# A change to a kernel

A Trainium2 kernel in raw Bass for eight cores. Each change is traced through the code before it is run; then its result is given, and at the end why.

## The inputs

The reference program's inputs, by name, type and shape, before any split over the cores:

~~~text
L0_attn_x: float32 [32, 256, 128]
L0_attn_W_in: float32 [128, 512]
L0_attn_conv_w: float32 [256, 4]
L0_attn_conv_b: float32 [256]
L0_attn_W_x: float32 [256, 96]
L0_attn_W_dt: float32 [64, 256]
L0_attn_b_dt: float32 [256]
L0_attn_A_log: float32 [256, 16]
L0_attn_D: float32 [256]
L0_attn_W_out: float32 [256, 128]
L0_ffn_wqkv: float32 [2, 128, 1536]
L0_ffn_q_scale: float32 [2, 64]
L0_ffn_k_scale: float32 [2, 64]
L0_ffn_wo: float32 [2, 512, 128]
L0_ffn_ln_g: float32 [2, 128]
L0_ffn_ln_b: float32 [2, 128]
L0_ffn_w1: float32 [2, 128, 682]
L0_ffn_b1: float32 [2, 682]
L0_ffn_w2: float32 [2, 341, 128]
L0_ffn_b2: float32 [2, 128]
L0_c: float32 [32, 128]
L0_wmod: float32 [128, 768]
~~~

## The kernel

This version passes the check below. Parts that the changes do not touch are left out, as marked.

~~~python
import math
from contextlib import ExitStack
import numpy as np
from concourse import mybir
FP32 = mybir.dt.float32
BF16 = mybir.dt.bfloat16
FP32R = mybir.dt.float32r
ALU = mybir.AluOpType
ACT = mybir.ActivationFunctionType
AX = mybir.AxisListType
CORES = 8
ALL_BATCH, SEQ, DIM = 32, 256, 128
BATCH = ALL_BATCH // CORES
INNER = 256
HALVES = INNER // 128
STATE = 16
TAPS = 4
# ... lines 18 to 20 left out
DEPTH = 2
HEADS, DH = 8, 64
WINDOW = 64
QKV = HEADS * DH
HID = 341
HID_BLOCKS = [(0, 128), (128, 128), (256, HID - 256)]
TOK = 2 * SEQ
PAIRS = BATCH // 2
LAST = PAIRS - 1
# ... lines 30 to 37 left out
def shape_constants():
    ident = np.eye(128, dtype=np.float32)
    center = (ident - np.float32(1.0 / 128)).astype(np.float32)
# ... lines 41 to 45 left out
    half = np.arange(0, DH, 2, dtype=np.float32)
# ... lines 47 to 52 left out
    scale = (base[None, :] ** power[:, None]).astype(np.float32)
    scale = np.concatenate([scale, scale], -1)
    sign = np.where(np.arange(DH) < DH // 2, -1.0, 1.0).astype(np.float32)
    cos, sin = np.cos(freqs), np.sin(freqs) * sign
    rope = np.stack([cos * scale, sin * scale, cos / scale, sin / scale], 1).astype(np.float32)
    rope = rope.reshape(2, 128, 4, DH).transpose(1, 0, 2, 3)
# ... lines 59 to 63 left out
def after(eng, sem, count):
    if count > 0:
        eng.wait_ge(sem, count)
# ... lines 67 to 70 left out
def block_kernel(nc, a, out):
    ctx = ExitStack()
    with ctx:
# ... lines 74 to 77 left out
        ident = sb("ident", [128, 128])
        identb = sb("identb", [128, 128], BF16)
        center = sb("center", [128, 128])
# ... lines 81 to 83 left out
        tables = sb("tables", [128, DEPTH, 2, 4, DH])
        conv_w = sb("conv_w", [128, HALVES, TAPS])
        conv_b = sb("conv_b", [128, HALVES])
        b_dt = sb("b_dt", [128, HALVES])
        a_neg = sb("a_neg", [128, HALVES, STATE])
        skip_d = sb("skip_d", [128, HALVES])
        wqkv = [sb(f"wqkv{i}", [128, DEPTH, 3 * QKV], FP32R) for i in range(2)]
# ... lines 91 to 93 left out
        wqkv_whole = [sb(f"wqkv_whole{i}", [128, 3 * QKV]) for i in range(1, DEPTH)]
        w1_whole = [sb(f"w1_whole{i}", [128, 2 * HID]) for i in range(DEPTH)]
        w1 = [sb(f"w1_{i}", [128, DEPTH, 2 * HID], FP32R) for i in range(2)]
# ... lines 97 to 103 left out
        mod = sb("mod", [128, 6, BATCH])
        x1 = sb("x1", [128, BATCH * SEQ])
        xf = sb("xf", [128, BATCH * SEQ])
        hf = [sb(f"hf{i}", [128, BATCH * SEQ], FP32R) for i in range(2)]
        low_banks = [ctx.enter_context(nc.psum_tensor(f"bank{i}", [128, 512], FP32)) for i in range(2)]
        dbu = ctx.enter_context(nc.psum_tensor("dbu", [128, HALVES, TOK], FP32))
        high_banks = [ctx.enter_context(nc.psum_tensor(f"bank{i}", [128, 512], FP32)) for i in range(4, 8)]
        psum = low_banks + [dbu[:, k, :] for k in range(HALVES)] + high_banks
        s_ident, s_center, s_cond, s_wmod, s_win = [sem(f"s_{n}") for n in "ident center cond wmod win".split()]
        s_w = sem("s_w")
        s_late = sem("s_late")
        s_cast = sem("s_cast")
        s_made = sem("s_made")
        s_wqkv = sem("s_wqkv")
        s_mod = sem("s_mod")
        z_last = sem("z_last")
        s_hi, s_lo = sem("s_hi"), sem("s_lo")
        s_set_act = sem("s_set_act")
        s_set_dve = sem("s_set_dve")
        s_set_pool = sem("s_set_pool")
# ... lines 124 to 131 left out
        us = [msb(f"us{i}", [128, HALVES, TOK]) for i in range(2)]
        sr = [msb(f"sr{i}", [128, HALVES, TOK]) for i in range(2)]
        z = msb("z", [128, HALVES, TOK])
        sq2, rstd2 = msb("sq2", [128, TOK]), msb("rstd2", [128, TOK])
        w_out = msb("w_out", [128, HALVES, DIM])
        e_ctx = ExitStack()
        def esb(name, shape, dt=FP32):
            return e_ctx.enter_context(nc.sbuf_tensor(name, shape, dt))
        xin = [esb(f"xin{i}", [128, 4, DIM]) for i in range(PAIRS)]
        xs = esb("xs", [128, TOK])
        sq = esb("sq", [128, TOK])
        rstd = esb("rstd", [128, TOK])
        h_mod = esb("h_mod", [128, TOK])
        rope = esb("rope", [128, 2, 4, DH])
        qks = esb("qks", [128, DEPTH, 2, DH])
        cond = esb("cond", [BATCH, DIM])
        wmod = esb("wmod", [128, 6 * DIM])
        condT = esb("condT", [128, BATCH])
        gate_abs = esb("gate_abs", [128, 2, BATCH])
        gate_sign = esb("gate_sign", [128, 2, BATCH])
        w_in = esb("w_in", [128, 2 * INNER])
# ... lines 153 to 159 stand in the diff
        sp_abs = esb("sp_abs", [128, HALVES, TOK])
        sp_ln = esb("sp_ln", [128, HALVES, TOK])
        sel_row = esb("sel_row", [96, 32])
        parts, delta, du = [], [], []
# ... lines 164 to 169 left out
        dA = [esb(f"dA{i}", [128, HALVES, 2, SEQ]) for i in range(2)]
        hst = [esb(f"hst{i}", [128, HALVES, TOK]) for i in range(RING)]
        cs = [esb(f"cs{i}", [128, TOK]) for i in range(2)]
        WLOADS = [
            (conv_w[:, :, :], a["conv_w"].rearrange("(h p) k -> p h k", p=128)),
            (conv_b[:, :], a["conv_b"].rearrange("(h p) -> p h", p=128)),
            (w_x[:, :, :], a["W_x"].rearrange("(h p) k -> p h k", p=128)),
            (w_dt[:, :], a["W_dt"]),
            (b_dt[:, :], a["b_dt"].rearrange("(h p) -> p h", p=128)),
# ... lines 179 to 184 stand in the diff
            (qks[:, :, 0, :], a["q_scale"].partition_broadcast(128)),
            (qks[:, :, 1, :], a["k_scale"].partition_broadcast(128)),
            (w1_whole[0][:, :], a["w1"][0]),
            (wqkv_whole[1][:, :], a["wqkv"][1]),
# ... lines 189 to 197 left out
        for s in range(2):
            for layer in range(DEPTH):
                at = s * HID
                LATE_LOADS.append((b1[:, layer, s, 0:2],
                               a["b1"][layer, at:at + 256].rearrange("(j p) -> p j", p=128)))
                LATE_LOADS.append((b1[0:HID - 256, layer, s, 2:3],
                               a["b1"][layer, at + 256:at + HID].rearrange("(p j) -> p j", j=1)))
        ALL_W, ALL_LATE = 16 * len(WLOADS), 16 * len(LATE_LOADS)
# ... lines 206 to 215 stand in the diff
        (bcB_done, bcC_done, dA_done, dBu_done, scan_done, cs_done, hc_done,
         y_done, yd_done, z_done, out_done, xn_done, x1_done, cen2_done, sq2_done, var2_done,
         ln2_done, rstd2_done, hn2_done, xf_done) = [sem(n) for n in (
# ... lines 219 to 239 left out
        on = [asb(f"on{i}", [128, QKV]) for i in range(2)]
# ... lines 241 to 245 left out
        mid = [asb(f"mid{i}", [128, SEQ]) for i in range(3)]
# ... lines 247 to 258 left out
        (g_done, ge_done, mid_done_f, w2_done, xo_done, fo_done, fT_done, so_done) = [
            sem("f_" + n) for n in "g ge mid w2 xo fo fT so".split()]
        def tokens(buf, pair):
            return buf[:, pair * TOK:(pair + 1) * TOK]
        def rows_of(buf, e):
            at = (e % BATCH) * SEQ
# ... lines 265 to 267 left out
        def cols_of(pair, half):
            return slice(half * SEQ, (half + 1) * SEQ) if pair == 0 else slice(0, TOK)
        def seqs_of(pair, half):
# ... lines 271 to 276 stand in the diff
            return buf.rearrange("p (b s) -> p b s", s=SEQ)
        @block.sync
        def _(sp):
# ... lines 280 to 291 stand in the diff
                    sp.dma_start(dst, src).then_inc(s_w, 16)
                sp.dma_start(wqkv_whole[0][:, :], a["wqkv"][0]).then_inc(s_wqkv, 16)
                load_x(1, 1, slice(0, 4))
                for dst, src in LATE_LOADS:
                    sp.dma_start(dst, src).then_inc(s_late, 16)
            for u in range(FIRST_OUT, ITEMS):
                o = u - FIRST_OUT
                sp.wait_ge(so_done, o + 1)
                sp.dma_start(out_rows[o * SEQ:(o + 1) * SEQ, :].rearrange("(t p) d -> p t d", p=128),
                             so[o % 2][:, :, :]).then_inc(s_out[o % 2], 16)
            for par in range(2):
                sp.wait_ge(s_out[par], 16 * (BATCH // 2))
        @block.gpsimd
        def _(pool):
            pool.memset(mean_w[:, :], 1.0 / DIM)
            pool.memset(eps[:, :], EPS)
            pool.memset(rn_shift[:, :], 0.5 * SS_BITS * math.log(2.0))
            for k, scale in enumerate((QK_SCALE, 1.0)):
# ... lines 310 to 317 stand in the diff
            pool.wait_ge(s_center, 16)
            pool.wait_ge(s_set_pool, 3)
            for k in range(2):
                rows = slice(64 * k, 64 * k + 64)
                pool.tensor_copy(center_of[k][rows, :], center[rows, :]).then_inc(s_set_pool, 1)
            pool.wait_ge(s_set_pool, 5)
            pool.wait_ge(s_ident, 16)
            pool.tensor_copy(identb[:, :], ident[:, :])
            def head_delta(f, h, k):
                pool.wait_ge(pos_done[h], f * 2 + k + 1)
# ... lines 328 to 336 stand in the diff
            def mamba(pair):
                tail, head = pair > 0, pair < LAST
# ... lines 339 to 349 stand in the diff
                    if tail and n == 2:
# ... lines 351 to 365 stand in the diff
                        pool.memset(hT[k][n][:, 0:1].bitcast(FP32), 0.0)
                    pool.memset(vs[k][:, :, :, DH:DH + 1], 1.0).then_inc(s_set_pool, 1)
                pool.wait_ge(s_set_pool, 7)
            def shift_rest(e):
# ... lines 370 to 372 left out
                hi, lo = hT[e % 2]
# ... lines 374 to 421 left out
            for b in SLOTS:
# ... lines 423 to 427 left out
                if has(b + 1):
                    add_rotated(b + 1, 0, 0)
                    add_rotated(b + 1, 0, 1)
                    newton(b + 1, 0)
# ... lines 432 to 445 stand in the diff
            act.wait_ge(s_set_pool, 1)
            def state(pair, n):
# ... lines 448 to 457 left out
            def head_x(f, h):
# ... lines 459 to 462 left out
                act.activation(xs[:, c], head_banks(f, h)[0][:, c], ACT.Copy).then_inc(xs_done[h], 1)
            def head_square(f, h):
                c = cols_of(f, h)
                act.wait_ge(cen_done[h], f + 1)
                act.activation(sq[:, c], head_banks(f, h)[1][:, c], ACT.Square).then_inc(sq_done[h], 1)
            def head_rstd(f, h):
                c = cols_of(f, h)
                act.wait_ge(var_done[h], f + 1)
                after(act, hn_done[1], f)
# ... lines 472 to 493 stand in the diff
                    act.wait_ge(cv_done[h][k], f + 1)
                    after(act, yd_done, f - 1)
                    act.activation(seqs(us[f][:, k, cols_of(f, h)]), cv[:, k, seqs_of(f, h), :],
                                   ACT.Silu).then_inc(us_done[h], 1)
            def head_rank(f, h):
                bank, c = head_banks(f, h)[0], cols_of(f, h)
                act.wait_ge(xdbl_done[h], f + 1)
                after(act, dt_done[1], 2 * f)
                act.activation(dr[:, c], bank[0:RANK, c], ACT.Copy).then_inc(dr_done[h], 1)
                after(act, bcC_done, (f - 1) * STATE)
                act.activation(parts[f][0:32, c], bank[RANK:RANK + 2 * STATE, c], ACT.Copy).then_inc(hi_done[h], 1)
            def head_softplus(f, h, channels):
# ... lines 506 to 516 stand in the diff
                    act.wait_ge(abs_done[h], f * 2 + k + 1)
                    act.activation(sp_abs[:, k, c], sp_abs[:, k, c], ACT.Exp, scale=-1.0).then_inc(exp_done[h], 1)
                for k in channels:
                    act.wait_ge(exp_done[h], f * 2 + k + 1)
                    after(act, delta_done[1], f * 2)
                    act.activation(sp_ln[:, k, c], sp_abs[:, k, c], ACT.Ln, bias=1.0).then_inc(spl_done[h], 1)
            def tail_square(e):
                act.wait_ge(cen2_done, e + 1)
                after(act, xf_done, e)
                act.activation(sq2[:, :], tail_banks(e)[0][:, :], ACT.Square).then_inc(sq2_done, 1)
            def tail_rstd(e):
                act.wait_ge(var2_done, e + 1)
                after(act, hn2_done, e)
# ... lines 530 to 541 stand in the diff
                act.wait_ge(delta_done[1], pair * 2 + 2)
                after(act, delta_done[0], 2 if pair == 0 else 0)
                for n in range(STATE):
                    state(pair, n)
                    if head and n == 1:
                        head_x(pair + 1, 1)
                    if head and n == 2:
# ... lines 549 to 576 stand in the diff
                        squares(0, 0, 1)
            def squares(e, t, c):
# ... lines 579 to 581 left out
            def norms(e, t):
# ... lines 583 to 585 left out
                act.activation(ln_ss[t][:, :], ssm[t][:, :], ACT.Ln, scale=2.0 ** SS_BITS).then_inc(lss_done, 1)
                act.wait_ge(lss_done, k + 1)
                after(act, rn_done, k - 1)
                act.activation(rn_est[t][:, :], ln_ss[t][:, :], ACT.Exp, scale=-0.5,
                               bias=rn_shift[:, 0:1]).then_inc(est_done, 1)
# ... lines 591 to 607 left out
            def exps(e, t, hp):
# ... lines 609 to 611 left out
                for k in range(4):
                    h = 2 * k + hp
                    last = act.activation(pr[hp][:, k, :], sc[hp][:, k * 128:(k + 1) * 128], ACT.Exp,
                                          scale=rn[e % 2][t][:, h:h + 1], bias=nb[hp][:, k:k + 1])
# ... lines 616 to 631 left out
            def gelu_rows(u, j):
# ... lines 633 to 636 left out
                act.activation(ge[k % 2][0:m, :], front[j % 2][0:m, 0:SEQ], ACT.Gelu,
                               bias=b1[0:m, u // BATCH, 1, j:j + 1]).then_inc(ge_done, 1)
            def keep_out(u):
# ... lines 640 to 642 left out
                act.activation(so[o % 2][:, :, :], front[1][:, 0:SEQ].rearrange("p (t d) -> p t d", t=2),
                               ACT.Copy).then_inc(so_done, 1)
# ... lines 645 to 648 left out
            for h in range(2):
                head_rstd(0, h)
# ... lines 651 to 670 stand in the diff
            act.wait_ge(s_set_pool, 7)
            squares(0, 1, 0)
# ... lines 673 to 736 left out
        def _(dve):
            half = DH // 2
            def scalar_of(k, pair, j):
                return mod[:, k, pair * 2 + j:pair * 2 + j + 1]
            def head_norm(f, h):
                c = cols_of(f, h)
# ... lines 743 to 748 stand in the diff
                    c = slice(j * SEQ, (j + 1) * SEQ)
# ... lines 750 to 774 stand in the diff
                dve.wait_ge(us_done[h], f * 2 + 2)
                dve.tensor_tensor(du[f][:, :, c], delta[f][:, :, c], us[f][:, :, c],
                                  ALU.mult).then_inc(du_done[h], 1)
            def state(pair, n):
# ... lines 779 to 781 left out
                dve.tensor_tensor(dbu[:, :, :], du[pair][:, :, :],
                                  bB[:, :].unsqueeze(1).broadcast_to([128, HALVES, TOK]),
                                  ALU.mult).then_inc(dBu_done, 1)
# ... lines 785 to 799 left out
            def tail_gate(e):
# ... lines 801 to 806 left out
                if e == LAST:
                    dve.wait_ge(yd_done, e + 1)
                    dve.tensor_tensor(z[:, :, :], z[:, :, :], sr[e][:, :, :], ALU.mult).then_inc(z_last, 1)
            def tail_residual(e):
                dve.wait_ge(out_done, e + 1)
                dve.wait_ge(x1_done, e + 1)
                for j in range(2):
                    cur = x1[:, e * TOK + j * SEQ:e * TOK + (j + 1) * SEQ]
                    last = dve.scalar_tensor_tensor(cur, tail_banks(e)[0][:, j * SEQ:(j + 1) * SEQ], scalar_of(2, e, j),
                                                    cur, ALU.mult, ALU.add)
                last.then_inc(xn_done, 1)
# ... lines 818 to 823 stand in the diff
                                             sq2[:, j * SEQ:(j + 1) * SEQ], scalar_of(4, e, j),
                                             scalar_of(3, e, j), ALU.mult, ALU.add)
                last.then_inc(xf_done, 1)
            def mamba(pair):
                tail, head = pair > 0, pair < LAST
                dve.wait_ge(du_done[1], pair + 1)
                for n in range(STATE):
                    state(pair, n)
                    if tail and n == 2:
                        tail_gate(pair - 1)
# ... lines 834 to 855 stand in the diff
                dve.tensor_scalar(dst[0:64, :], x[0:64, :], 1.0, None, ALU.mult)
                return dve.tensor_scalar(dst[64:128, 1:SEQ], x[64:128, 0:SEQ - 1], 1.0, None, ALU.mult)
            def shift_in(e):
                if e < BATCH:
                    dve.wait_ge(xf_done, e // 2 + 1)
                else:
                    dve.wait_ge(xo_done, e - BATCH + 1)
                after(dve, v_done, 2 * e - 2)
                shifted(hT[e % 2][0], rows_of(xf, e)).then_inc(ht_done, 1)
            def rotate(e, t, c):
                layer = e // BATCH
# ... lines 867 to 937 left out
            def residual_out(u):
                layer, seq = divmod(u, BATCH)
# ... lines 940 to 956 left out
            dve.tensor_tensor(condT[:, :], condT[:, :], psum[2][:, 0:BATCH], ALU.mult).then_inc(s_set_dve, 1)
            dve.wait_ge(s_made, 2)
            dve.tensor_copy(sel[:, :, :], sel_row[:, :].unsqueeze(2).broadcast_to([96, 32, 128])).then_inc(s_made, 1)
            mod_rows = [bank[:, 0:6 * BATCH].rearrange("p (k b) -> p k b", k=6) for bank in psum[3:5]]
            dve.wait_ge(s_mod, 2)
            dve.tensor_copy(mod[:, 0, :], mod_rows[0][:, 0, :]).then_inc(s_set_dve, 1)
            dve.tensor_scalar(mod[:, 1, :], mod_rows[0][:, 1, :], 1.0, None, ALU.add).then_inc(s_set_dve, 1)
            dve.wait_ge(s_set_dve, 5)
            for h in range(2):
                head_norm(0, h)
# ... lines 967 to 977 stand in the diff
            dve.tensor_scalar(mod[:, 4, :], mod[:, 4, :], 1.0, None, ALU.add)
            for n, k in enumerate((2, 5)):
                dve.tensor_scalar(gate_abs[:, n, :], mod[:, k, :], -1.0, None, ALU.mult).then_inc(s_set_dve, 1)
                dve.tensor_scalar(gate_sign[:, n, :], mod[:, k, :], 0.0, 2.0, ALU.is_ge, ALU.mult)
            dve.wait_ge(s_set_dve, 8)
            for n, k in enumerate((2, 5)):
                dve.tensor_tensor(gate_abs[:, n, :], gate_abs[:, n, :], mod[:, k, :], ALU.max).then_inc(s_set_dve, 1)
            dve.wait_ge(s_set_dve, 10)
            dve.tensor_scalar(gate_abs[:, :, :], gate_abs[:, :, :], 0.25, None, ALU.max).then_inc(s_set_dve, 1)
            dve.wait_ge(s_set_dve, 11)
            dve.scalar_tensor_tensor(mod[:, 2:6:3, :], gate_sign[:, :, :], -1.0, gate_abs[:, :, :],
# ... lines 989 to 1015 stand in the diff
            tail_gate(LAST)
            rotate(0, 1, 0)
# ... lines 1018 to 1069 left out
        def _(pe):
# ... lines 1071 to 1077 left out
            def head_center(f, h):
                c = cols_of(f, h)
                pe.wait_ge(xs_done[h], f + 1)
                pe.matmul(head_banks(f, h)[1][:, c], center[:, :], xs[:, c], start=True, stop=True
                          ).then_inc(cen_done[h], 1)
            def head_var(f, h):
                c = cols_of(f, h)
                pe.wait_ge(sq_done[h], f + 1)
                pe.matmul(head_banks(f, h)[0][:, c], mean_w[:, :], sq[:, c], start=True, stop=True
                          ).then_inc(var_done[h], 1)
            def head_u(f, h):
                c = cols_of(f, h)
                pe.wait_ge(h_done[h], f + 1)
                for k in range(HALVES):
                    pe.matmul(head_banks(f, h)[k][:, c], w_in[:, k * 128:(k + 1) * 128], h_mod[:, c],
                              start=True, stop=True).then_inc(u_done[h], 1)
# ... lines 1094 to 1101 stand in the diff
                pe.wait_ge(us_done[h], f * 2 + 2)
                for k in range(HALVES):
                    last = pe.matmul(head_banks(f, h)[0][0:RANK + 2 * STATE, c], w_x[:, k, :], us[f][:, k, c],
                                     start=(k == 0), stop=(k == HALVES - 1))
                last.then_inc(xdbl_done[h], 1)
            def head_dt(f, h):
                c = cols_of(f, h)
                pe.wait_ge(dr_done[h], f + 1)
                after(pe, ln2_done, f - 1)
                pe.matmul(head_banks(f, h)[1][:, c], w_dt[:, 0:128], dr[:, c], start=True, stop=True
                          ).then_inc(dt_done[h], 1)
# ... lines 1113 to 1159 left out
            def mamba(pair):
                tail, head = pair > 0, pair < LAST
                pe.wait_ge(split_done[1], pair + 1)
                broadcast(pair, 0)
                for n in range(STATE):
                    if n + 1 < STATE:
                        broadcast(pair, n + 1)
                    if head and n == 0:
                        head_transpose(pair + 1, 1)
                    if head and n == 1:
# ... lines 1170 to 1194 stand in the diff
                        reduce_state(pair, n - LAG)
                    elif tail:
                        reduce_state(pair - 1, n - LAG + STATE)
# ... lines 1198 to 1202 left out
            def query_key(e, t, c):
# ... lines 1204 to 1207 left out
                        after(pe, so_done, e - 2 - FIRST_OUT)
                else:
# ... lines 1210 to 1216 stand in the diff
                weights = [w[:, e // BATCH, c * QKV:(c + 1) * QKV] for w in wqkv]
                split_matmul(front[c][:, :], tokens_of, weights, ((0, 0), (0, 1)), True, False)
# ... lines 1219 to 1239 left out
            def scores(e, t, hp):
                q = 4 * e + part(t, hp)
                rows = slice(64 * hp, 64 * hp + 64)
# ... lines 1243 to 1315 left out
                pe.matmul(op[0][:, 0:SEQ], mean_w[:, :], a_sq[:, :], start=True, stop=True).then_inc(avar_done, 1)
            def gate_rows(u, j):
# ... lines 1318 to 1324 stand in the diff
                    if j:
                        after(pe, so_done, u - FIRST_OUT)
                else:
                    pe.wait_ge(mid_done_f, 3 * u + 1)
                bank = front[j % 2]
# ... lines 1330 to 1349 left out
            pe.wait_ge(s_ident, 16)
            pe.wait_ge(s_cond, 16)
            pe.transpose(psum[2][:, 0:BATCH], cond[:, :], ident[0:BATCH, 0:BATCH]).then_inc(s_mod, 1)
            head_transpose(0, 0)
            def mod_rows(rows, bank):
                for k in rows:
                    last = pe.matmul(bank[:, k * BATCH:(k + 1) * BATCH], wmod[:, k * DIM:(k + 1) * DIM],
                                     condT[:, :], start=True, stop=True)
                last.then_inc(s_mod, 1)
# ... lines 1359 to 1378 stand in the diff
                head_dt(0, h)
            pe.wait_ge(s_made, 3)
# ... lines 1381 to 1491 left out
~~~

## The check

Each version is built for the chip and then run in the instruction-level simulator with its race detector on. The run must end, and the outputs must be finite and agree with the reference within bounds. A version can fail by a data race, a semaphore race, a deadlock, NaN or inf, wrong values, a read of memory that it has not written, or a refusal by the build. The simulator fills memory that was never written with NaN and refuses most reads of bytes that still belong to an earlier tile.

## Change 1, to the kernel above

~~~diff
--- before.py
+++ after.py
@@ -153,7 +153,6 @@
         w_x = esb("w_x", [128, HALVES, RANK + 2 * STATE])
         w_dt = esb("w_dt", [RANK, INNER])
         wqkv_whole.insert(0, esb("wqkv_whole0", [128, 3 * QKV]))
-        ub = esb("ub", [128, HALVES, 2, TAPS - 1 + SEQ])
         cv = esb("cv", [128, HALVES, 2, SEQ])
         dr_rest = esb("dr_rest", [96, TOK])
         dr, rest = dr_rest[0:RANK, :], dr_rest[64:96, :]
@@ -179,6 +178,7 @@
             (a_neg[:, :, :], a["A_log"].rearrange("(h p) k -> p h k", p=128)),
             (skip_d[:, :], a["D"].rearrange("(h p) -> p h", p=128)),
             (w_out[:, :, :], a["W_out"].rearrange("(h p) k -> p h k", p=128)),
+            (wmod[:, 2 * DIM:], a["wmod"][:, 2 * DIM:]),
         ]
         LATE_LOADS = [
             (rope[:, :, :, :], a["c_rope"].rearrange("p (b k d) -> p b k d", b=2, k=4)),
@@ -206,10 +206,10 @@
         pA, pB = psum[0:2]
         bC, bB, yp = psum[4], psum[5], psum[6:8]
         (xT_done, xs_done, cen_done, sq_done, var_done, ln_done, rstd_done, hn_done, h_done,
-         u_done, ub_done, res_done, sr_done, cv0_done, us_done, xdbl_done, dr_done,
+         u_done, res_done, sr_done, cv0_done, us_done, xdbl_done, dr_done,
          hi_done, rest_done, mid_done, split_done, dt_done, abs_done, exp_done, spl_done, pos_done,
          delta_done, du_done) = [[sem(f"first_{n}"), sem(n)] for n in (
-             "xT xs cen sq var ln rstd hn h u ub res sr cv0 us xdbl dr hi rest mid split dt abs "
+             "xT xs cen sq var ln rstd hn h u res sr cv0 us xdbl dr hi rest mid split dt abs "
              "exp spl pos delta du").split()]
         conv_step, cv_done = [[[sem(f"{first}{n}_half{k}") for k in range(HALVES)] for first in ("first_", "")]
                               for n in ("conv", "cv")]
@@ -271,6 +271,8 @@
             return slice(half, half + 1) if pair == 0 else slice(0, 2)
         def head_banks(pair, half):
             return psum[6:8] if (pair, half) == (0, 1) else psum[0:2]
+        def res_banks(pair):
+            return psum[2:4] if pair == 0 else psum[0:2]
         def tail_banks(pair):
             return (pA, pB) if pair < LAST else yp
         def seqs(buf):
@@ -280,12 +282,9 @@
             def load_x(pair, h, tiles):
                 rows = x_rows[pair * TOK:(pair + 1) * TOK, :].rearrange("(t p) d -> p t d", p=128)
                 sp.dma_start(xin[pair][:, tiles, :], rows[:, tiles, :]).then_inc(s_x[pair][h], 16)
-            sp.dma_start(ident[:, :], a["c_ident"]).then_inc(s_ident, 16)
-            sp.dma_start(cond[:, :], a["c"]).then_inc(s_cond, 16)
             load_x(0, 0, slice(0, 2))
             load_x(0, 1, slice(2, 4))
-            sp.dma_start(center[:, :], a["c_center"]).then_inc(s_center, 16)
-            sp.dma_start(wmod[:, :], a["wmod"]).then_inc(s_wmod, 16)
+            sp.dma_start(wmod[:, 0:2 * DIM], a["wmod"][:, 0:2 * DIM]).then_inc(s_wmod, 16)
             sp.dma_start(w_in[:, :], a["W_in"]).then_inc(s_win, 16)
             with nc.allow_non_contiguous_dma(reason="short vectors put one element on a partition, once"):
                 for dst, src in WLOADS:
@@ -310,8 +309,8 @@
                 pool.memset(newton_a[:, k * HEADS:(k + 1) * HEADS], -0.5 * scale)
                 pool.memset(newton_b[:, k * HEADS:(k + 1) * HEADS], 1.5 * scale)
             for k in range(2):
-                pool.memset(dA[k][:, :, :, 0:1], 0.0)
-            pool.memset(ub[:, :, :, 0:TAPS - 1], 0.0).then_inc(s_set_pool, 1)
+                last = pool.memset(dA[k][:, :, :, 0:1], 0.0)
+            last.then_inc(s_set_pool, 1)
             pool.dma_start(mask[:, :, :], a["c_mask"].rearrange("p (t m) -> p t m", t=2)).then_inc(s_cast, 16)
             for k in range(2):
                 pool.memset(center_of[k][:, :], 0.0).then_inc(s_set_pool, 1)
@@ -328,9 +327,37 @@
                 pool.wait_ge(spl_done[h], f * 2 + k + 1)
                 d = delta[f][:, k, cols_of(f, h)]
                 pool.tensor_tensor(d, d, sp_ln[:, k, cols_of(f, h)], ALU.add).then_inc(delta_done[h], 1)
+            def head_split(f, h):
+                c = cols_of(f, h)
+                pool.wait_ge(rest_done[h], f + 1)
+                pool.tensor_copy(parts[f][64:96, c], rest[:, c]).then_inc(mid_done[h], 1)
+                pool.wait_ge(mid_done[h], f + 1)
+                pool.tensor_tensor(parts[f][32:64, c], rest[:, c], parts[f][64:96, c],
+                                   ALU.subtract).then_inc(split_done[h], 1)
+            def head_du(f, h):
+                c = cols_of(f, h)
+                pool.wait_ge(delta_done[h], f * 2 + 2)
+                pool.wait_ge(us_done[h], f * 2 + 2)
+                pool.tensor_tensor(du[f][:, :, c], delta[f][:, :, c], us[f][:, :, c],
+                                   ALU.mult).then_inc(du_done[h], 1)
             def tail_gate(e):
                 pool.wait_ge(yd_done, e + 1)
                 pool.tensor_tensor(z[:, :, :], z[:, :, :], sr[e][:, :, :], ALU.mult).then_inc(z_done, 1)
+            def make_tables():
+                half = DH // 2
+                pool.wait_ge(s_late, ALL_LATE)
+                for layer in range(DEPTH):
+                    for c in range(2):
+                        scale_of = qks[:, layer, c, :]
+                        pool.tensor_tensor(tables[:, layer, :, 2 * c, :], rope[:, :, 2 * c, :],
+                                           scale_of.unsqueeze(1).broadcast_to([128, 2, DH]), ALU.mult)
+                        for s in range(2):
+                            o = 1 - s
+                            last = pool.tensor_tensor(tables[:, layer, :, 2 * c + 1, s * half:(s + 1) * half],
+                                                      rope[:, :, 2 * c + 1, s * half:(s + 1) * half],
+                                                      scale_of[:, o * half:(o + 1) * half].unsqueeze(1)
+                                                      .broadcast_to([128, 2, half]), ALU.mult)
+                last.then_inc(s_made, 1)
             def head_keep(f):
                 pool.wait_ge(xs_done[1], f + 1)
                 pool.tensor_copy(tokens(x1, f), xs[:, :]).then_inc(x1_done, 1)
@@ -339,11 +366,17 @@
                 for n in range(STATE):
                     g = pair * STATE + n
                     if head and n == 10:
+                        pool.wait_ge(hc_done, g)
+                        head_split(pair + 1, 1)
+                        pool.wait_ge(split_done[1], pair + 2)
+                    if head and n == 11:
                         head_delta(pair + 1, 1, 0)
-                    if head and n == 11:
+                    if head and n == 12:
                         head_delta(pair + 1, 1, 1)
                     pool.wait_ge(scan_done, g + 1)
                     pool.wait_ge(cs_done, g + 1)
+                    if pair == 0 and n == 1:
+                        make_tables()
                     tile = hst[n % RING][:, :, :]
                     pool.tensor_tensor(tile, tile, cs[n % 2][:, :].unsqueeze(1).broadcast_to([128, HALVES, TOK]),
                                        ALU.mult).then_inc(hc_done, 1)
@@ -351,15 +384,22 @@
                         tail_gate(pair - 1)
                     if head and n == 5:
                         head_keep(pair + 1)
+                    if head and n == 13:
+                        head_du(pair + 1, 1)
+                    if pair == LAST and n in LOW_PARTS:
+                        high_count, low = LOW_PARTS[n]
+                        pool.wait_ge(s_hi, high_count)
+                        low_part(*low).then_inc(s_lo, 1)
                     if pair == LAST and n == 10:
                         first_sets()
-                    if pair == LAST and n == 11:
+                    if pair == LAST and n == 13:
                         pool.wait_ge(hc_done, g + 1)
                         shift_rest(0)
             def low_part(whole, parts_of, layer):
                 hi, lo = [part[:, layer, :] for part in parts_of]
                 return pool.tensor_tensor(lo, whole[layer][:, :], hi.bitcast(FP32), ALU.subtract)
-            LOW_PARTS = {0: (3, (w1_whole, w1, 0)), 1: (1, (wqkv_whole, wqkv, 1)), 3: (5, (w1_whole, w1, 1))}
+            LOW_PARTS = {3: (1, (wqkv_whole, wqkv, 0)), 5: (4, (w1_whole, w1, 0)),
+                         7: (4, (wqkv_whole, wqkv, 1)), 9: (6, (w1_whole, w1, 1))}
             def first_sets():
                 for k in range(2):
                     for n in range(2):
@@ -432,14 +472,13 @@
                     scale_key(b + 1, 0)
                     add_rotated(b + 1, 1, 0)
                     add_rotated(b + 1, 1, 1)
-                if b in LOW_PARTS:
-                    high_count, low = LOW_PARTS[b]
-                    pool.wait_ge(s_hi, high_count)
-                    low_part(*low).then_inc(s_lo, 1)
                 if has(b - 1):
                     norm_rest(b - 1)
         @block.scalar
         def _(act):
+            act.dma_start(ident[:, :], a["c_ident"]).then_inc(s_ident, 16)
+            act.dma_start(center[:, :], a["c_center"]).then_inc(s_center, 16)
+            act.dma_start(cond[:, :], a["c"]).then_inc(s_cond, 16)
             act.preload_act_table_set("natural_log_exp_and_others")
             act.wait_ge(s_mod, 1)
             act.activation(condT[:, :], psum[2][:, 0:BATCH], ACT.Exp, scale=-1.0).then_inc(s_set_act, 1)
@@ -472,22 +511,27 @@
                 act.activation(rstd[:, c], head_banks(f, h)[0][:, c], ACT.Ln, bias=eps[:, 0:1]).then_inc(ln_done[h], 1)
                 act.wait_ge(ln_done[h], f + 1)
                 act.activation(rstd[:, c], rstd[:, c], ACT.Exp, scale=-0.5).then_inc(rstd_done[h], 1)
-            def head_u(f, h):
+            def head_modulate(f, h):
+                act.wait_ge(hn_done[h], f + 1)
+                for j in range(2):
+                    c = slice(j * SEQ, (j + 1) * SEQ)
+                    last = act.activation(h_mod[:, c], h_mod[:, c], ACT.Identity,
+                                          scale=mod[:, 1, f * 2 + j:f * 2 + j + 1],
+                                          bias=mod[:, 0, f * 2 + j:f * 2 + j + 1])
+                last.then_inc(h_done[h], 1)
+            def head_tap(f, h):
                 for k in range(HALVES):
                     act.wait_ge(u_done[h], f * 2 + k + 1)
-                    after(act, cv_done[1][k], f)
-                    act.activation(ub[:, k, seqs_of(f, h), TAPS - 1:], seqs(head_banks(f, h)[k][:, cols_of(f, h)]),
-                                   ACT.Copy).then_inc(ub_done[h], 1)
-            def head_tap(f, h):
-                for k in range(HALVES):
-                    act.wait_ge(ub_done[h], f * 2 + k + 1)
-                    act.activation(cv[:, k, seqs_of(f, h), :], ub[:, k, seqs_of(f, h), 0:SEQ], ACT.Identity,
-                                   scale=conv_w[:, k, 0:1], bias=conv_b[:, k:k + 1]).then_inc(cv0_done[h], 1)
+                    after(act, us_done[1], f * 2)
+                    act.activation(cv[:, k, seqs_of(f, h), :], seqs(head_banks(f, h)[k][:, cols_of(f, h)]), ACT.Identity,
+                                   scale=conv_w[:, k, TAPS - 1:TAPS], bias=conv_b[:, k:k + 1]).then_inc(cv0_done[h], 1)
             def head_gate(f, h):
+                if f == 0:
+                    act.wait_ge(res_done[1], 2)
                 for k in range(HALVES):
                     act.wait_ge(res_done[h], f * 2 + k + 1)
                     after(act, z_done, f - 1)
-                    act.activation(sr[f][:, k, cols_of(f, h)], head_banks(f, h)[k][:, cols_of(f, h)],
+                    act.activation(sr[f][:, k, cols_of(f, h)], res_banks(f)[k][:, cols_of(f, h)],
                                    ACT.Silu).then_inc(sr_done[h], 1)
             def head_silu(f, h):
                 for k in range(HALVES):
@@ -506,11 +550,13 @@
                 c = cols_of(f, h)
                 after(act, dA_done, (f - 1) * STATE)
                 after(act, du_done[1], f - 1)
-                for k in channels:
+                for k in channels if f or h else ():
                     bank = head_banks(f, h)[1 - k]
                     act.wait_ge(dt_done[h], f * 2 + k + 1)
                     after(act, spl_done[h], f * 2 - 1 + k)
                     act.activation(sp_abs[:, k, c], bank[:, c], ACT.Abs, bias=b_dt[:, k:k + 1]).then_inc(abs_done[h], 1)
+                    if f == 0:
+                        continue
                     act.activation(delta[f][:, k, c], bank[:, c], ACT.Relu, bias=b_dt[:, k:k + 1]
                                    ).then_inc(pos_done[h], 1)
                 for k in channels:
@@ -530,12 +576,19 @@
                 act.activation(rstd2[:, :], tail_banks(e)[1][:, :], ACT.Ln, bias=eps[:, 0:1]).then_inc(ln2_done, 1)
                 act.wait_ge(ln2_done, e + 1)
                 act.activation(rstd2[:, :], rstd2[:, :], ACT.Exp, scale=-0.5).then_inc(rstd2_done, 1)
+            def tail_modulate(e):
+                act.wait_ge(hn2_done, e + 1)
+                for j in range(2):
+                    at = e * 2 + j
+                    last = act.activation(xf[:, at * SEQ:(at + 1) * SEQ], sq2[:, j * SEQ:(j + 1) * SEQ], ACT.Identity,
+                                          scale=mod[:, 4, at:at + 1], bias=mod[:, 3, at:at + 1])
+                last.then_inc(xf_done, 1)
             def high_part(whole, parts_of, layer):
                 if whole is w1_whole:
                     act.wait_ge(b1_done, 1)
                     act.activation(whole[layer][:, :], whole[layer][:, :], ACT.Copy,
                                    scale=ln_g[:, layer:layer + 1]).then_inc(s_hi, 1)
-                    act.wait_ge(s_hi, 2 + 2 * layer)
+                    act.wait_ge(s_hi, 3 + 2 * layer)
                 act.activation(parts_of[0][:, layer, :], whole[layer][:, :], ACT.Copy).then_inc(s_hi, 1)
             def mamba(pair):
                 tail, head = pair > 0, pair < LAST
@@ -549,28 +602,36 @@
                         head_square(pair + 1, 1)
                     if head and n == 3:
                         head_rstd(pair + 1, 1)
+                    if head and n == 4:
+                        head_modulate(pair + 1, 1)
                     if head and n == 5:
-                        head_u(pair + 1, 1)
                         head_tap(pair + 1, 1)
-                    if head and n == 7:
+                    if head and n == 8:
+                        act.preload_act_table_set("silu_and_others")
                         head_gate(pair + 1, 1)
                         head_silu(pair + 1, 1)
                         act.preload_act_table_set("natural_log_exp_and_others")
                     if tail and n == 8:
                         tail_square(pair - 1)
-                    if head and n == 8:
+                    if head and n == 9:
                         head_rank(pair + 1, 1)
                     if tail and n == 10:
                         tail_rstd(pair - 1)
-                    if head and n == 9:
+                    if tail and n == 12:
+                        tail_modulate(pair - 1)
+                    if head and n == 10:
                         head_softplus(pair + 1, 1, [0])
-                    if head and n == 10:
+                    if head and n == 11:
                         head_softplus(pair + 1, 1, [1])
-                    if pair == 0 and n == 11:
+                    if pair == 0 and n == 12:
+                        act.wait_ge(s_wqkv, 16)
+                        high_part(wqkv_whole, wqkv, 0)
+                    if pair == 0 and n == 13:
+                        act.wait_ge(s_late, ALL_LATE)
                         high_part(wqkv_whole, wqkv, 1)
-                    if pair == 0 and n == 12:
+                    if pair == 0 and n == 15:
                         high_part(w1_whole, w1, 0)
-                    if pair == 0 and n == 13:
+                    if pair == LAST and n == 1:
                         high_part(w1_whole, w1, 1)
                     if pair == LAST and n == 14:
                         squares(0, 0, 0)
@@ -651,20 +712,18 @@
             act.preload_act_table_set("silu_and_others")
             act.wait_ge(s_w, ALL_W)
             for h in range(2):
-                head_u(0, h)
                 head_tap(0, h)
             for h in range(2):
                 head_gate(0, h)
             for h in range(2):
                 head_silu(0, h)
+                if h == 0:
+                    head_rank(0, 0)
+            head_rank(0, 1)
             act.preload_act_table_set("natural_log_exp_and_others")
-            for h in range(2):
-                head_rank(0, h)
+            act.activation(a_neg[:, :, :], a_neg[:, :, :], ACT.Exp).then_inc(s_set_act, 1)
             for h in range(2):
                 head_softplus(0, h, range(HALVES))
-                if h == 0:
-                    act.activation(a_neg[:, :, :], a_neg[:, :, :], ACT.Exp).then_inc(s_set_act, 1)
-            act.wait_ge(s_late, ALL_LATE)
             act.wait_ge(s_set_dve, SET_DVE)
             for pair in range(PAIRS):
                 mamba(pair)
@@ -743,6 +802,8 @@
                 dve.wait_ge(rstd_done[h], f + 1)
                 after(dve, res_done[1], 2 * f)
                 dve.tensor_tensor(h_mod[:, c], head_banks(f, h)[1][:, c], rstd[:, c], ALU.mult).then_inc(hn_done[h], 1)
+                if f:
+                    return
                 dve.wait_ge(hn_done[h], f + 1)
                 sequences = seqs_of(f, h)
                 for j in range(sequences.start, sequences.stop):
@@ -750,25 +811,44 @@
                     last = dve.tensor_scalar(h_mod[:, c], h_mod[:, c], scalar_of(1, f, j),
                                              scalar_of(0, f, j), ALU.mult, ALU.add)
                 last.then_inc(h_done[h], 1)
-            def head_conv(f, h, k, tap):
-                if tap == 1:
+            def head_conv(f, h, k, back):
+                if back == 1:
                     dve.wait_ge(cv0_done[h], f * 2 + k + 1)
                 else:
-                    dve.wait_ge(conv_step[h][k], f * (TAPS - 2) + tap - 1)
+                    dve.wait_ge(conv_step[h][k], f * (TAPS - 2) + back - 1)
                 at = seqs_of(f, h)
-                dve.scalar_tensor_tensor(cv[:, k, at, :], ub[:, k, at, tap:tap + SEQ], conv_w[:, k, tap:tap + 1],
-                                         cv[:, k, at, :], ALU.mult, ALU.add
-                                         ).then_inc((cv_done if tap == TAPS - 1 else conv_step)[h][k], 1)
+                tap = TAPS - 1 - back
+                rows = cv[:, k, at, back:]
+                u = seqs(head_banks(f, h)[k][:, cols_of(f, h)])[:, :, 0:SEQ - back]
+                dve.scalar_tensor_tensor(rows, u, conv_w[:, k, tap:tap + 1], rows, ALU.mult, ALU.add
+                                         ).then_inc((cv_done if back == TAPS - 1 else conv_step)[h][k], 1)
             def head_split(f, h):
                 c = cols_of(f, h)
                 bc = head_banks(f, h)[0][RANK:RANK + 2 * STATE, c]
                 dve.wait_ge(hi_done[h], f + 1)
                 dve.tensor_tensor(rest[:, c], bc, parts[f][0:32, c], ALU.subtract).then_inc(rest_done[h], 1)
+                if f:
+                    return
                 dve.wait_ge(rest_done[h], f + 1)
                 dve.tensor_copy(parts[f][64:96, c], rest[:, c]).then_inc(mid_done[h], 1)
                 dve.wait_ge(mid_done[h], f + 1)
                 dve.tensor_tensor(parts[f][32:64, c], rest[:, c], parts[f][64:96, c],
                                   ALU.subtract).then_inc(split_done[h], 1)
+            def head_positive(h):
+                c = cols_of(0, h)
+                for k in range(HALVES):
+                    bank = head_banks(0, h)[1 - k]
+                    dve.wait_ge(dt_done[h], k + 1)
+                    if h == 1:
+                        dve.wait_ge(abs_done[1], k + 1)
+                    if h == 0:
+                        dve.tensor_scalar(sp_abs[:, k, c], bank[:, c], b_dt[:, k:k + 1], 0.0, ALU.add, ALU.min)
+                    dve.tensor_scalar(delta[0][:, k, c], bank[:, c], b_dt[:, k:k + 1], 0.0, ALU.add,
+                                      ALU.max).then_inc(pos_done[h], 1)
+                    if h == 0:
+                        dve.wait_ge(pos_done[h], k + 1)
+                        dve.tensor_tensor(sp_abs[:, k, c], delta[0][:, k, c], sp_abs[:, k, c],
+                                          ALU.subtract).then_inc(abs_done[h], 1)
             def head_du(f, h):
                 c = cols_of(f, h)
                 dve.wait_ge(delta_done[h], f * 2 + 2)
@@ -818,6 +898,8 @@
             def tail_norm(e):
                 dve.wait_ge(rstd2_done, e + 1)
                 dve.tensor_tensor(sq2[:, :], tail_banks(e)[0][:, :], rstd2[:, :], ALU.mult).then_inc(hn2_done, 1)
+                if e < LAST:
+                    return
                 dve.wait_ge(hn2_done, e + 1)
                 for j in range(2):
                     last = dve.tensor_scalar(xf[:, e * TOK + j * SEQ:e * TOK + (j + 1) * SEQ],
@@ -834,22 +916,20 @@
                     if head and n == 3:
                         head_norm(pair + 1, 1)
                     if head and n == 5:
-                        for tap in range(1, TAPS):
-                            head_conv(pair + 1, 1, 0, tap)
+                        for back in range(1, TAPS):
+                            head_conv(pair + 1, 1, 0, back)
                     if head and n == 6:
-                        for tap in range(1, TAPS):
-                            head_conv(pair + 1, 1, 1, tap)
+                        for back in range(1, TAPS):
+                            head_conv(pair + 1, 1, 1, back)
                     if tail and n == 6:
                         tail_residual(pair - 1)
-                    if head and n == 8:
+                    if head and n == 9:
                         head_split(pair + 1, 1)
                     if tail and n == 11:
                         tail_norm(pair - 1)
-                    if head and n == 13:
-                        head_du(pair + 1, 1)
-                    if head and n == 14:
+                    if head and n == 15:
                         add_bias()
-                    if pair == LAST and n == 11:
+                    if pair == LAST and n == 13:
                         dve.wait_ge(s_set_pool, 7)
                         shift_in(0)
             def shifted(dst, x):
@@ -967,11 +1047,9 @@
             dve.wait_ge(s_set_pool, 1)
             dve.wait_ge(s_w, ALL_W)
             for h in range(2):
-                for tap in range(1, TAPS):
+                for back in range(1, TAPS):
                     for k in range(HALVES):
-                        head_conv(0, h, k, tap)
-            dve.wait_ge(s_wqkv, 16)
-            dve.tensor_copy(wqkv[0][:, 0, :], wqkv_whole[0][:, :]).then_inc(s_made, 1)
+                        head_conv(0, h, k, back)
             dve.wait_ge(s_mod, 3)
             dve.tensor_copy(mod[:, 2:, :], mod_rows[1][:, 2:, :]).then_inc(s_set_dve, 1)
             dve.wait_ge(s_set_dve, 6)
@@ -989,27 +1067,16 @@
                                      ALU.add, ALU.mult).then_inc(s_set_dve, 1)
             for h in range(2):
                 head_split(0, h)
-            dve.wait_ge(s_made, 4)
-            dve.tensor_tensor(wqkv[1][:, 0, :], wqkv_whole[0][:, :], wqkv[0][:, 0, :].bitcast(FP32),
-                              ALU.subtract).then_inc(s_made, 1)
+                head_positive(h)
             dve.wait_ge(s_set_act, 2)
             dve.tensor_scalar(a_neg[:, :, :], a_neg[:, :, :], -1.0, None, ALU.mult).then_inc(s_set_dve, 1)
-            dve.wait_ge(s_late, ALL_LATE)
-            for layer in range(DEPTH):
-                for c in range(2):
-                    scale_of = qks[:, layer, c, :]
-                    dve.tensor_tensor(tables[:, layer, :, 2 * c, :], rope[:, :, 2 * c, :],
-                                      scale_of.unsqueeze(1).broadcast_to([128, 2, DH]), ALU.mult)
-                    for s in range(2):
-                        o = 1 - s
-                        dve.tensor_tensor(tables[:, layer, :, 2 * c + 1, s * half:(s + 1) * half],
-                                          rope[:, :, 2 * c + 1, s * half:(s + 1) * half],
-                                          scale_of[:, o * half:(o + 1) * half].unsqueeze(1)
-                                          .broadcast_to([128, 2, half]), ALU.mult)
-                head_du(0, layer)
+            for h in range(2):
+                head_du(0, h)
+                dve.wait_ge(sr_done[h], 2)
             for pair in range(PAIRS):
                 mamba(pair)
             shift_in(1)
+            dve.wait_ge(s_made, 4)
             rotate(0, 0, 0)
             rotate(0, 0, 1)
             norm_sums(0, 0)
@@ -1094,8 +1161,9 @@
             def head_res(f, h):
                 c = cols_of(f, h)
                 for k in range(HALVES):
-                    pe.wait_ge(ub_done[h], f * 2 + k + 1)
-                    pe.matmul(head_banks(f, h)[k][:, c], w_in[:, INNER + k * 128:INNER + (k + 1) * 128],
+                    if f:
+                        pe.wait_ge(cv_done[1][k], 2)
+                    pe.matmul(res_banks(f)[k][:, c], w_in[:, INNER + k * 128:INNER + (k + 1) * 128],
                               h_mod[:, c], start=True, stop=True).then_inc(res_done[h], 1)
             def head_xdbl(f, h):
                 c = cols_of(f, h)
@@ -1170,25 +1238,25 @@
                         head_center(pair + 1, 1)
                     if head and n == 2:
                         head_var(pair + 1, 1)
-                    if head and n == 11:
+                    if head and n == 13:
                         bias_rows()
                     if tail and n == 4:
                         pe.wait_ge(b1_done, 3)
                         tail_out(pair - 1)
                     if head and n == 4:
                         head_u(pair + 1, 1)
-                    if head and n == 6:
+                    if head and n == 7:
                         head_res(pair + 1, 1)
                     if tail and n == 7:
                         tail_center(pair - 1)
-                    if head and n == 7:
+                    if head and n == 8:
                         head_xdbl(pair + 1, 1)
                     if tail and n == 9:
                         tail_var(pair - 1)
-                    if head and n == 8:
+                    if head and n == 9:
                         head_dt(pair + 1, 1)
                     if pair == LAST and n == 14:
-                        pe.wait_ge(s_made, 5)
+                        pe.wait_ge(s_lo, 1)
                         query_key(0, 0, 0)
                         query_key(0, 0, 1)
                     if n >= LAG:
@@ -1210,7 +1278,7 @@
                     after(pe, vs_done, 2 * (e - 1) + c + 1)
                     after(pe, *((xo_done, e - 2) if c else (mid_done_f, 3 * (e - 2))))
                     if e == BATCH:
-                        pe.wait_ge(s_lo, 2)
+                        pe.wait_ge(s_lo, 3)
                     if e == 0:
                         pe.wait_ge(*((ln2_done, LAST) if c else (hn2_done, LAST)))
                 tokens_of = [h[:, t * 128:(t + 1) * 128] for h in hT[e % 2]]
@@ -1318,7 +1386,7 @@
                 at, m = HID_BLOCKS[j]
                 pe.wait_ge(hf_done, u + 1)
                 if u % BATCH == 0:
-                    pe.wait_ge(s_lo, 1 + 2 * (u // BATCH))
+                    pe.wait_ge(s_lo, 2 + 2 * (u // BATCH))
                 if j < 2:
                     pe.wait_ge(vs_done, min(2 * u + 5 + j, 2 * ITEMS))
                     after(pe, *((xo_done, u) if j else (mid_done_f, 3 * u)))
@@ -1359,20 +1427,20 @@
             pe.wait_ge(s_center, 16)
             head_center(0, 0)
             head_transpose(0, 1)
+            pe.wait_ge(s_set_pool, 1)
+            head_var(0, 0)
+            head_center(0, 1)
             pe.wait_ge(s_set_dve, 3)
             pe.wait_ge(s_wmod, 16)
             mod_rows(range(0, 2), psum[3])
-            head_center(0, 1)
-            pe.wait_ge(s_set_pool, 1)
-            for h in range(2):
-                head_var(0, h)
+            head_var(0, 1)
             pe.wait_ge(s_win, 16)
             for h in range(2):
                 head_u(0, h)
             for h in range(2):
                 head_res(0, h)
+            pe.wait_ge(s_w, ALL_W)
             mod_rows(range(2, 6), psum[4])
-            pe.wait_ge(s_w, ALL_W)
             for h in range(2):
                 head_xdbl(0, h)
             for h in range(2):
~~~

### Trace

1. Inventory, in diff order.
 - `ub` (4*2*2*259 = 4144 B) and `ub_done` go; esb tiles after `ub` move down by about as much.
 - `wmod` is loaded in two parts, the second on `s_w`.
 - `res_banks(0)` = `psum[2:4]`. `ident`, `center` and `cond` are loaded from the scalar queue.
 - Pool gains `head_split`, `head_du`, `make_tables`, and low parts at n = 3, 5, 7, 9.
 - ACT gains `head_modulate` and `tail_modulate`. `head_tap` reads PSUM; high parts are renumbered on `s_hi`.
 - DVE convolves straight from PSUM and gains `head_positive`; `wqkv` work and tables leave it.
 - PE reorders its prologue, and `s_lo` counts change.

2. Convolution arithmetic. Old: `ub[t+tap]` with 3 zeros in front is u[t+tap-3]. New: `tap = TAPS-1-back`, rows `back:` take u[0:SEQ-back], hence u[t-back], the same term. ACT's base uses tap 3 over all rows. For f=0 u is [128,1,256] and for f=1 [128,2,256]; `cv[:, k, at, back:]` matches. `conv_step` at f=1 waits 2+1 and 2+2, after 2 increments in f=0. Only one operand is PSUM. The taps agree.

3. Do ACT and DVE share a bank? ACT tap k=0 reads bank 0 after `u_done` 1 while PE writes bank 1. DVE enters bank 0 after `cv0_done` 1 while ACT is in bank 1, then waits `cv0_done` 2. h=1 uses banks 6 and 7 likewise. For f=1, PE's overwrite waits `cv_done[1][k]` >= 2 (one per pair), which follows both readers. `cv` reuse waits `us_done[1]` >= 2. Separated.

4. Banks 2 and 3 for `head_res(0, h)`. Earlier users: the condT transpose, last read before `s_set_dve` 3, which PE waits; and mod_rows in bank 3, copied by DVE before `wait_ge(s_set_dve, 5)` and so before `h_done`. ACT's gate first waits `res_done[1]` 2, so PE has left both banks. DVE's `dbu` writes follow `dve.wait_ge(sr_done[h], 2)` for both h. That line closes the overwrite.

5. Second half of `wmod`. Read by `mod_rows(range(2, 6))`, now placed after `pe.wait_ge(s_w, ALL_W)`; `ALL_W` comes from `len(WLOADS)`. The first half is waited by `s_wmod`. `s_mod` still runs 1, 2, 3.

6. PE prologue: can `head_var(0, 0)` before `head_center(0, 1)` block? It needs sq(0,0), hence cen(0,0) and xs(0,0), whose PE work all stands earlier. ACT's exact order is left out, but both transposes precede it. `mean_w` is covered by `s_set_pool` 1. No cycle is visible.

7. `head_positive`. h=0: min into `sp_abs`, max into `delta`, wait `pos_done`, subtract: max - min = |x|. DVE is a FIFO, so completion of the max covers the min. h=1: ACT does Abs (`f or h` is true), skips Relu, and DVE waits `abs_done[1]` k+1 before the same bank: ACT in bank 6, DVE in bank 7. DVE's order split(0), positive(0), split(1): positive(0) needs `dt_done[0]`, whose PE path needs xdbl(0,1), us(0,1) and silu(0,1), and ACT has rank(0,0) before that, needing only xdbl(0,0). No loop closes.

8. Pair 1 staggering inside mamba(0). n=3 norm (DVE), n=4 modulate (ACT) then `head_u` (PE), n=5 tap, n=5/6 conv, n=7 res, n=8 gate, silu and xdbl, n=9 rank, rest and dt, n=10 pool split and softplus 0, n=11 delta 0 and softplus 1, n=12 delta 1, n=13 du. PE issues broadcast(n+1) before each head item, so the states that its partners must first pass are fed. Every wait points to the same or an earlier n. DVE mamba(1) waits `du_done[1]` 2, supplied by Pool at n=13.

9. Semaphores newly raised by two engines: `mid_done[1]`, `split_done[1]`, `du_done[1]`, `h_done[1]`, `pos_done[1]`, `xf_done` and `s_made`. Pool's split inc to 2 follows `rest_done` 2, which follows PE's broadcast start that waited for 1. ACT's f=1 Relu comes after its wait on `delta_done[1]` 2. `xf_done`: ACT's 1 at n=12 precedes DVE's `shift_in(0)` wait at n=13, and DVE's own increment comes after that. Ordered.

10. Pool split writes partitions 32:64 from 64:96, across Q7 cores. The Trainium skill's GPSIMD page demands a semaphore wait for data another core wrote; here `mid_done`, the leading `hc_done` g wait and the trailing `split_done` wait stand. Both inputs start at 64. Legality of a shifted output on GpSimd is not stated by the Trainium skill; SBUF only, no PSUM.

11. Late loads. DVE and ACT lose their early `s_late` wait. Pool waits it at n=1 before hc 2. PE at n=13 has waited `hc_done` for earlier states through `reduce_state` (waits left out, though the ring needs them), so `bias_rows` is covered; DVE at n=15 by the hst ring; ACT by its own wait at n=13. Tables: `s_made` goes 3 to 4, and DVE waits 4 before `rotate`.

12. High and low counts. s_hi: wqkv0 1, wqkv1 2, w1_0 scale 3 (waits 3) and 4, w1_1 5 (waits 3+2) and 6. Low: needs 1, 4, 4, 6. s_lo 1 to 4 = wqkv0, w1_0, wqkv1, w1_1. PE waits 1, 3, then 2 and 4: correct. The high copies are covered through Pool's wait. `LOW_PARTS` is defined beside `first_sets`, which mamba already used.

13. `wqkv_whole0` is early-region memory, now read by Pool at LAST n=3. The printed early writers of the later region are `first_sets` (Pool, n=10), then Pool, DVE and ACT behind `s_set_pool` 7. Ordered.

14. The shift of about 4144 B brings dA, hst and cs lower, nearer to attention tiles written before the scan ends. About 28 KB of dead tiles precede the old `ub`, and cv, dr_rest, sp_abs and sp_ln follow it; `hT` and `vs` are small beside that. The order of the attention tiles is left out, so this stays open and is not counted as a fault.

15. `tail_modulate(0)` waits `hn2_done` 1; `tail_square(1)` waits `xf_done` 1 before reusing `sq2`. For LAST the modulation stays on DVE.

16. Weighing: no printed line gives a fault. The riskiest new access is the residual matmul into banks 2 and 3, which `dbu` overwrites; `dve.wait_ge(sr_done[h], 2)` closes it. Residual doubt lies in the shifted layout and Pool's partition shift. The forecast is a pass.

Verdict before the run: it passes the check (chance of passing: 79 in 100).

### Result

The version passed the check. It also gave the right result on a Trainium2 chip.

## Why change 1 passed

A near version failed with a semaphore race:

~~~text
SemaphoreRace: PE (I-3057) waits for semaphore $103 s_wmod >= 16, which can be met by SP (I-54) (incremented it to 16) and also by SP (I-64) (incremented it to 32): on hardware the wait may pass after either.
~~~

From that version to this one:

~~~diff
--- before.py
+++ after.py
@@ -179,4 +179,5 @@
             (skip_d[:, :], a["D"].rearrange("(h p) -> p h", p=128)),
             (w_out[:, :, :], a["W_out"].rearrange("(h p) k -> p h k", p=128)),
+            (wmod[:, 2 * DIM:], a["wmod"][:, 2 * DIM:]),
         ]
         LATE_LOADS = [
@@ -289,5 +290,4 @@
                 for dst, src in WLOADS:
                     sp.dma_start(dst, src).then_inc(s_w, 16)
-                sp.dma_start(wmod[:, 2 * DIM:], a["wmod"][:, 2 * DIM:]).then_inc(s_wmod, 16)
                 sp.dma_start(wqkv_whole[0][:, :], a["wqkv"][0]).then_inc(s_wqkv, 16)
                 load_x(1, 1, slice(0, 4))
@@ -527,4 +527,6 @@
                                    scale=conv_w[:, k, TAPS - 1:TAPS], bias=conv_b[:, k:k + 1]).then_inc(cv0_done[h], 1)
             def head_gate(f, h):
+                if f == 0:
+                    act.wait_ge(res_done[1], 2)
                 for k in range(HALVES):
                     act.wait_ge(res_done[h], f * 2 + k + 1)
@@ -838,4 +840,6 @@
                     bank = head_banks(0, h)[1 - k]
                     dve.wait_ge(dt_done[h], k + 1)
+                    if h == 1:
+                        dve.wait_ge(abs_done[1], k + 1)
                     if h == 0:
                         dve.tensor_scalar(sp_abs[:, k, c], bank[:, c], b_dt[:, k:k + 1], 0.0, ALU.add, ALU.min)
@@ -1436,7 +1440,6 @@
             for h in range(2):
                 head_res(0, h)
-            pe.wait_ge(s_wmod, 32)
+            pe.wait_ge(s_w, ALL_W)
             mod_rows(range(2, 6), psum[4])
-            pe.wait_ge(s_w, ALL_W)
             for h in range(2):
                 head_xdbl(0, h)
~~~

The easiest place to break is the split load of `wmod`. The first half, `wmod[:, 0:2 * DIM]`, feeds `mod_rows(range(0, 2), psum[3])` behind `pe.wait_ge(s_wmod, 16)`. In the near version the second half also raised `s_wmod`, so the message reports a wait for 16 that SP I-54 (to 16) or SP I-64 (to 32) could meet.

The Trainium skill's DMA page gives the rule. A DMA's 16 counts come from engines that finish independently, and completion is not in issue order. With two DMAs in flight on one semaphore, the later one's early counts can fill the wait before the first has landed.

This version gives `s_wmod` a single load. The second half sits in `WLOADS`, so `ALL_W` becomes 16 * 9 = 144. `pe.wait_ge(s_w, ALL_W)` now stands before `mod_rows(range(2, 6), psum[4])`. The printed waits on `s_w` ask for the full total, so no partial mix can pass them.

Two other new waits keep engines apart. `act.wait_ge(res_done[1], 2)` holds ACT off banks 2 and 3 until PE has finished both residual halves. `dve.wait_ge(abs_done[1], k + 1)` holds DVE off a bank that ACT's Abs reads. The near run's message does not concern them; no run of a version lacking only them is shown.

The trace in hindsight. The forecast was right. Step 5 decides the case: it puts the second half behind `ALL_W` and the first behind `s_wmod`, though it does not say that sharing `s_wmod` would race. Steps 4 and 7 correctly use the other two new waits.

Step 10 is false in "across Q7 cores" and "data another core wrote". Cores count from the operand's start partition, so the 32-partition copy to 64:96 and the subtract from it both run on cores 0 and 1, with each core reading its own output. The `mid_done` wait holds regardless.

Steps 6, 11, 13 and 14 leaned on left-out lines. The result settles for this version that the shifted layout and the Pool partition shift (input at 64, output at 32) are accepted, and the chip result was right.

To carry over. When one load is split into two DMAs that can be in flight together, give the part that is waited for early a semaphore of its own, and count the other part in a total that every reader awaits in full. Check that each reader of the second part stands behind that total.
